# A change to a kernel

A Trainium2 kernel in raw Bass. Each change is traced through the code before it is run; then its result is given, and at the end why.

## The inputs

From the reference program:

~~~python
kernel_name = 'mk_gnn_resnorm_d1_gnn_r8_4b4870'
~~~

The reference program's inputs, by name, type and shape:

~~~text
x: float32 [6250, 128]
src: int32 [200000]
dst: int32 [200000]
edge_type_32: int32 [200000]
node_type_16: int32 [6250]
L0_gnn_Wk: float32 [2, 16, 128, 128]
L0_gnn_Wq: float32 [2, 16, 128, 128]
L0_gnn_Wv: float32 [2, 16, 128, 128]
L0_gnn_Wa: float32 [2, 16, 128, 128]
L0_gnn_Watt: float32 [2, 8, 32, 16, 16]
L0_gnn_Wmsg: float32 [2, 8, 32, 16, 16]
L0_gnn_pri: float32 [2, 8, 32]
L0_gnn_skip: float32 [2, 16]
L0_gnn_ln_g: float32 [2, 128]
L0_gnn_ln_b: float32 [2, 128]
L0_gnn_ff_w: float32 [128, 128]
L0_gnn_ff_b: float32 [128]
~~~

## The kernel

This version passes the check below. Parts that the changes do not touch are left out, as marked.

~~~python
from contextlib import ExitStack
import numpy as np
import concourse.bass as bass
from concourse import mybir
F32 = mybir.dt.float32
BF16 = mybir.dt.bfloat16
I32 = mybir.dt.int32
ALU = mybir.AluOpType
ACT = mybir.ActivationFunctionType
AX = mybir.AxisListType.X
ds = bass.ds
P = 128
N, E, D = 6250, 200000, 128
H, HS, NT, RT, L = 8, 16, 16, 32, 2
# ... lines 15 to 17 left out
CT = 16
QT = CT // 4
# ... lines 20 to 27 left out
REC = D + H
ITEMS = NK + NT - 1
QDUMP = NPAD + P
TP = 8
# ... lines 32 to 34 left out
ONE = 1
# ... lines 36 to 38 left out
assert ET % GT == 0 and FULL == P - 1 and CT * H == P
def program(nc, x, src, dst, etype, ntype, Wk, Wq, Wv, Wa, Watt, Wmsg, pri, skip, ln_g, ln_b, ff_w, ff_b, out):
# ... lines 41 to 58 left out
    part_d = dram("part_d", (EP, REC))
    max_d = dram("max_d", (ET * H, 2))
# ... lines 61 to 71 left out
    before = sb(whole, "before", [P, P])
    lane = sb(whole, "lane", [P, P])
    lane_bf = sb(whole, "lane_bf", [P, P], BF16)
    part = sb(whole, "part", [P, 1])
# ... lines 76 to 125 left out
    with nc.Block() as block:
# ... lines 127 to 129 left out
        def _(pool):
            pool.iota(lane[:], [[1, P]], base=0, channel_multiplier=0,
                      allow_small_or_imprecise_dtypes=True).then_inc(s_const, 1)
            pool.iota(part[:], [[0, 1]], base=0, channel_multiplier=1,
                      allow_small_or_imprecise_dtypes=True).then_inc(s_const, 1)
            pool.iota(iota_hp[:], [[1, CT], [0, H]], base=0, channel_multiplier=0,
# ... lines 136 to 158 left out
        def _(dve):
# ... lines 160 to 172 left out
            dve.tensor_scalar(ident[:], lane[:], part[:], None, ALU.is_equal)
            dve.tensor_scalar(before[:], lane[:], part[:], None, ALU.is_gt)
            dve.tensor_scalar(pad_info[:, 0:1], part[0:NPAD - N, :], float(N), None, ALU.add)
            dve.tensor_copy(lane_bf[:], lane[:])
            dve.tensor_scalar(spread[:], iota_hp[0:CT, :], part[0:CT, :], -BIG, ALU.is_equal, ALU.mult).then_inc(s_dve, 1)
# ... lines 178 to 221 left out
    turn_ps = ps(st, "turn_ps", [P, 2, 512])
    by_tile = lambda a: a.rearrange("(g t) -> t g", t=GT)
    with nc.Block() as block:
# ... lines 225 to 259 left out
        def _(dve):
            dve.wait_ge(s_load, 64)
            dve.wait_ge(s_i, 1)
            dve.tensor_tensor(local_g[:], rank_g[:], rank_g[:, :, 0:1].broadcast_to([GT, NG, P]), ALU.subtract).then_inc(s_dve, 1)
# ... lines 264 to 270 left out
            dve.tensor_scalar(single_g[:], local_g[:, :, P - 1], 0.0, None, ALU.is_equal).then_inc(s_ready, 1)
# ... lines 272 to 276 left out
            dve.tensor_tensor(hot_high[:], lane[0:GT, 0:NK].unsqueeze(1).broadcast_to([GT, NG, NK]),
                              high[:].unsqueeze(2).broadcast_to([GT, NG, NK]), ALU.is_equal)
            dve.tensor_tensor(hot_low[:], lane[0:GT, :].unsqueeze(1).broadcast_to([GT, NG, P]),
                              low[:].unsqueeze(2).broadcast_to([GT, NG, P]), ALU.is_equal).then_inc(s_dve, 1)
            dve.wait_ge(s_span, 48)
            dve.tensor_tensor(move_c[:], span_c[:, 0, 0:1].broadcast_to([NCH, CT]), span_c[:, 0, :], ALU.subtract)
# ... lines 283 to 289 left out
            dve.tensor_tensor(window_bf[:], rank_g[:], base_g[:].unsqueeze(2).broadcast_to([GT, NG, P]), ALU.subtract).then_inc(s_win, 1)
        @block.scalar
        def _(act):
            for g in range(NG):
                act.wait_ge(s_pe, g + 1)
                act.copy(local_c[:, g * GT:(g + 1) * GT], turn_ps[:, g % 2, 0:GT])
                act.copy(row_c[:, g * GT:(g + 1) * GT], turn_ps[:, g % 2, GT:2 * GT]).then_inc(s_act, 1)
        @block.tensor
        def _(pe):
            pe.wait_ge(s_load, 64)
            pe.wait_ge(s_dve, 1)
            for g in range(NG):
                if g >= 2:
                    pe.wait_ge(s_act, g - 1)
                for i, tile in enumerate((local_g, row_g)):
                    last = pe.transpose(turn_ps[:, g % 2, i * GT:(i + 1) * GT], tile[:, g, :], ident[0:GT, 0:GT])
# ... lines 306 to 336 left out
    with nc.Block() as block:
# ... lines 338 to 362 left out
        def _(sp):
# ... lines 364 to 366 left out
            sp.dma_start(types[:, 0:N], ntype.rearrange("(a n) -> a n", a=1).broadcast_to([NT, N])).then_inc(s_load, 16)
# ... lines 368 to 370 left out
        def _(dve):
# ... lines 372 to 386 left out
            dve.tensor_scalar(is_type[:], types[:], part[0:NT, :], None, ALU.is_equal).then_inc(s_dve, 1)
# ... lines 388 to 398 left out
            dve.tensor_tensor(off[:, 3:4], off[:, 2:3], part[0:NT, :], ALU.add).then_inc(s_dve, 1)
# ... lines 400 to 407 left out
            dve.tensor_tensor(edges[:, :, 0, :], edges[:, :, 0, :], info[:, :, 0:1].broadcast_to([P, NK, P]), ALU.is_equal)
# ... lines 409 to 448 left out
    def project(tag, source, weight, result, cols, typed=True, sync=None, gpsimd=None):
# ... lines 450 to 458 left out
        with nc.Block() as block:
# ... lines 460 to 467 left out
            def stage_round(act, i):
                for b in range(U):
# ... lines 470 to 472 left out
                    act.copy(stage[:, b, :], source[:, ds(k, 1), :].rearrange("p a d -> p (a d)")).then_inc(s_stage, 1)
            def copy_round(act, i):
                act.wait_ge(s_turn, i * U + U)
                act.wait_ge(s_prod, ONE + i * U)
                act.copy(turned[:], stage_ps[:, 0:U, :]).then_inc(s_turned, 1)
            @block.scalar
            def _(act):
                act.sem_inc(s_prod, ONE)
# ... lines 481 to 507 left out
            def _(dve):
                dve.memset(mask[:], 0.0).then_inc(s_free, 3)
                with dve.Fori(0, rounds) as i:
                    for b in range(U):
                        n = i * U + b
                        if not typed:
                            dve.wait_ge(s_prod, ONE + n + 1)
# ... lines 515 to 520 left out
                        dve.tensor_tensor(mask[:, b:b + 1], type_c[:, ds(k, 1)], item_tc[:, ds(n, 1)], ALU.is_equal).then_inc(s_mask, 1)
                        dve.wait_ge(s_prod, ONE + n + 1)
# ... lines 523 to 534 left out
    def norm_rows(dve, s, count, s_square, s_root, rows, square, mean, var, finish):
        def wide(a, ks):
            return a[:, ks].unsqueeze(2).broadcast_to([P, ks.stop - ks.start, D])
# ... lines 538 to 560 left out
    with nc.Fori(0, L) as l:
# ... lines 562 to 586 left out
        def load_edge_w(sp):
            for h in range(H):
                sp.dma_start(pri_c[h * HS:(h + 1) * HS, :], pri[ds(l, 1), h, :].broadcast_to([HS, RT])).then_inc(s_ew, 16)
            for i, w in enumerate((Watt, Wmsg)):
                for h in range(H):
                    rows = slice(h * HS, (h + 1) * HS)
                    cols = slice(h * HS % HALF, h * HS % HALF + HS)
                    sp.dma_start(edge_w[rows, i, :, cols], w[ds(l, 1), h, :, :, :].rearrange("a t i o -> i (a t) o")
                                 ).then_inc(s_ew, 16)
            sp.wait_ge(s_ew, 16 * 3 * H)
# ... lines 597 to 616 left out
        with nc.Block() as block:
# ... lines 618 to 628 left out
            def _(pool):
                for s in (s_kc, s_vc):
                    pool.sem_inc(s, ONE)
                with pool.Fori(0, NK // TU) as i:
                    for j in range(TU):
                        pool.wait_ge(s_row, i * TU + j + 1)
                        for q in range(NPC):
                            n = (i * TU + j) * NPC + q
                            pool.wait_ge(s_kc, ONE + (n + 1) * 2)
                            pool.wait_ge(s_vc, ONE + (n + 1) * 2)
# ... lines 639 to 659 left out
            def _(pe):
                pe.wait_ge(s_stage, 1)
                turn(pe, 0)
                with pe.Fori(0, NK // TU) as i:
                    for j in range(TU):
                        n = i * TU + j
                        pe.wait_ge(s_turned, n + 1)
                        for g in range(RT // TG):
# ... lines 668 to 670 left out
                            ts = slice(g // 2 * TP, (g // 2 + 1) * TP)
                            pe.wait_ge(s_scaled, g // 2 + 1)
                            for a, (bank, s, s_copied) in enumerate(((k_ps, s_k, s_kc), (v_ps, s_v, s_vc))):
                                rows = half_of(a, g)
                                if g >= 2:
                                    pe.wait_ge(s_copied, ONE + n * (RT // TG) + g - 1)
                                else:
                                    pe.wait_ge(s_copied, ONE + n * (RT // TG))
                                pe.matmul(bank[:, g % 2, :], kv_t[rows, slot[j], a, :],
                                          edge_w[rows, a, ts, :].rearrange("p t o -> p (t o)"),
                                          start=True, stop=True).then_inc(s, 1)
            def fill(eng, copy, a, n, g, bank, s, s_copied):
# ... lines 683 to 686 left out
                copy(piece[:, q, :, a * D + rows.start:a * D + rows.stop],
                     bank[:, g % 2, :].rearrange("p (t o) -> p t o", t=TP)).then_inc(s_copied, 1)
            @block.vector
            def _(dve):
                dve.wait_ge(s_turn, 1)
                dve.tensor_copy(kv_t[:, 0], kvt_ps[:, 0]).then_inc(s_turned, 1)
                for q in range(NPC):
                    ts = slice(q * TP, (q + 1) * TP)
                    dve.scalar_tensor_tensor(edge_w[:, 0, ts], edge_w[:, 0, ts], HS ** -0.5,
                                             pri_c[:, ts].unsqueeze(2).broadcast_to([P, TP, HALF]), ALU.mult, ALU.mult).then_inc(s_scaled, 1)
# ... lines 697 to 705 left out
            def _(act):
                act.copy(kv_in[:, 0, :], qkv[:, 0, D:3 * D]).then_inc(s_stage, 1)
                with act.Fori(0, NK // TU) as i:
                    for j in range(TU):
                        n = i * TU + j
                        act.copy(row_s[:, j, :], piece_i[:, ds(n, 1), :].rearrange("p a q -> p (a q)")).then_inc(s_row, 1)
                        act.copy(kv_in[:, slot[j + 1], :], qkv[:, ds(n + 1, 1), D:3 * D].rearrange("p a f -> p (a f)")
                                 ).then_inc(s_stage, 1)
                        for g in range(RT // TG):
                            fill(act, act.copy, 1, n, g, v_ps, s_v, s_vc)
# ... lines 716 to 721 left out
        local_b = sb(st, "local_b", [P, 2, CT * P], BF16)
        flag = sb(st, "flag", [CT, 2, 2, P])
        of_rank = sb(st, "of_rank", [P, 2, CT, P])
        to_rank = sb(st, "to_rank", [P, 2, CT, P])
        kq = sb(st, "kq", [P, CT, D])
        score = sb(st, "score", [P, P])
        score_t = sb(st, "score_t", [P, P])
        run_max = sb(st, "run_max", [P, P])
        rank_max = sb(st, "rank_max", [P, P])
        below = sb(st, "below", [P, P])
        prob_t = sb(st, "prob_t", [P, P])
        ends_max = sb(st, "ends_max", [P, 2, 2])
        pv = sb(st, "pv", [P, 2, CT, REC])
        sums = sb(st, "sums", [P, 2, CT, REC])
        UB = 3
        batches = [(a, min(a + UB, CT)) for a in range(0, CT, UB)]
        qe_ps = ps(st, "qe_ps", [P, CT * D])
        turn_ps = ps(st, "turn_ps", [P, 4, P])
        sum_ps = ps(st, "sum_ps", [P, 3, 512])
        with nc.Block() as block:
            two = lambda n: [sem(f"e_{n}{b}") for b in range(2)]
            (s_idx, s_q, s_loc, s_flag, s_of, s_to, s_qe, s_kq, s_score, s_turn, s_turned, s_scan, s_below, s_exp,
             s_prob, s_pcol, s_used, s_ends, s_endsd, s_out, s_go) = (two(n) for n in (
                 "idx", "q", "loc", "flag", "of", "to", "qe", "kq", "score", "turn", "turned", "scan", "below",
                 "exp", "prob", "pcol", "used", "ends", "endsd", "out", "go"))
            s_win = sem("e_win")
            s_kv = [[sem(f"e_kv{b}{q}") for q in range(4)] for b in range(2)]
            s_pv = [[sem(f"e_pv{b}{q}") for q in range(4)] for b in range(2)]
            s_sum = [sem(f"e_sum{k}") for k in range(3)]
            s_sumc = [sem(f"e_sumc{k}") for k in range(3)]
            fwd_d = start_d[0:EP].rearrange("(c t e) -> c t e", t=CT, e=P)
            rev_d = start_d[1:EP + 1].rearrange("(c t e) -> c t e", t=CT, e=P)
            loc_d = local_d.rearrange("(c a n) -> c a n", a=1, n=CT * P)
            out_d = part_d.rearrange("(j c t) f -> c j t f", t=CT, j=P)
            ends_d = max_d.rearrange("(c p) k -> c p k", p=P)
            @block.gpsimd
            def _(pool):
                for s in (*s_turn, *s_used, *s_endsd, *s_out, *s_sumc, *(s for quarters in s_pv for s in quarters)):
                    pool.sem_inc(s, ONE)
                with pool.Fori(0, NCH // 2) as i:
                    for b in range(2):
                        pool.wait_ge(s_idx[b], i + 1)
                        pool.sem_inc(s_go[0], 1)
                        for t in range(CT):
                            if t % QT == 0:
                                pool.wait_ge(s_pv[b][t // QT], ONE + i)
                                pool.sem_inc(s_go[0], 1)
                            pool.indirect_dma_start(out=kv_e[:, b, t, :], out_offset=None, in_=table_d,
                                                    in_offset=bass.IndirectOffsetOnAxis(ap=row_s[:, b, t:t + 1], axis=0)
                                                    ).then_inc(s_kv[b][t // QT], 16)
            def kvs(eng, b, q, i):
                eng.wait_ge(s_kv[b][q], l * (NCH // 2 * 16 * QT) + (i + 1) * 16 * QT)
            def load_ranks(sp, c, b, i, first=False):
                if not first:
                    sp.wait_ge(s_qe[b], i * 4)
                sp.dma_start(local_b[:, b, :], loc_d[ds(c, 1), 0, :].broadcast_to([P, CT * P])).then_inc(s_loc[b], 16)
                slow = sp.value_load(slow_r[0:1, ds(c, 1)], min_val=0, max_val=1)
                with sp.If(slow == 0):
                    r = sp.value_load(first_r[0:1, ds(c * CT, 1)], min_val=0, max_val=NPAD)
                    sp.dma_start(q_w[:, b, 0, :], q_d[ds(r, P), :]).then_inc(s_q[b], 16)
                with sp.Else():
                    for t in range(CT):
                        r = sp.value_load(first_r[0:1, ds(c * CT + t, 1)], min_val=0, max_val=NPAD)
                        sp.dma_start(q_w[:, b, t, :], q_d[ds(r, P), :]).then_inc(s_win, 16)
                    sp.wait_ge(s_win, 16 * CT)
                    sp.sem_clear(s_win)
                    sp.sem_inc(s_q[b], 16)
            @block.sync
            def _(sp):
                for b in range(2):
                    load_ranks(sp, b, b, 0, first=True)
                with sp.Fori(0, NCH // 2) as i:
                    for b in range(2):
                        c = i * 2 + b
                        sp.wait_ge(s_turn[b], ONE + i)
                        sp.sem_inc(s_go[1], 1)
                        for d, rows in ((0, fwd_d), (1, rev_d)):
                            sp.dma_start(flag[:, b, d, :], rows[ds(c, 1), :, :].rearrange("a t e -> t (a e)")).then_inc(s_flag[b], 16)
                        load_ranks(sp, c + 2, b, i + 1)
                for b in range(2):
# ... lines 802 to 810 stand in the diff
                                  local_c[:, ds(c * CT + q * QT, QT)].unsqueeze(2).broadcast_to([P, QT, P]), ALU.is_equal
                                  ).then_inc(s_to[b], 1)
            @block.vector
            def _(dve):
                for b in range(2):
                    spread_ranks(dve, b, b, 0)
                for q in range(4):
                    place_edges(dve, 0, 0, 0, q)
                with dve.Fori(0, NCH // 2) as i:
                    for b in range(2):
                        c = i * 2 + b
                        for q in range(4):
                            ts = slice(q * QT, (q + 1) * QT)
                            dve.wait_ge(s_qe[b], i * 4 + q + 1)
                            kvs(dve, b, q, i)
                            dve.tensor_tensor(kq[:, ts], kv_e[:, b, ts, 0:D], qe_ps[:, q * QT * D:(q + 1) * QT * D].rearrange(
                                "p (t f) -> p t f", t=QT), ALU.mult).then_inc(s_kq[b], 1)
                            dve.wait_ge(s_kq[b], i * 4 + q + 1)
                            dve.tensor_reduce(score[:, q * QT * H:(q + 1) * QT * H], kq[:, ts].rearrange("p t (h d) -> p (t h) d", h=H),
                                              AX, ALU.add).then_inc(s_score[b], 1)
                            if q in (1, 2):
                                place_edges(dve, c + 1, 1 - b, i + b, 2 * q - 2)
                                place_edges(dve, c + 1, 1 - b, i + b, 2 * q - 1)
                        dve.wait_ge(s_turned[b], i + 1)
                        dve.tensor_tensor_scan(run_max[:], turn_ps[:, 1, :], score_t[:], -BIG, ALU.add, ALU.max).then_inc(s_scan[b], 1)
                        dve.wait_ge(s_scan[b], i * 2 + 1)
                        dve.tensor_tensor_scan(rank_max[:, ::-1], turn_ps[:, 2, ::-1], run_max[:, ::-1], -BIG, ALU.add, ALU.max
                                               ).then_inc(s_scan[b], 1)
# ... lines 839 to 850 stand in the diff
                for b in range(2):
                    act.copy(row_s[:, b, :], row_c[:, b * CT:(b + 1) * CT]).then_inc(s_idx[b], 1)
                with act.Fori(0, NCH // 2) as i:
                    for b in range(2):
                        c = i * 2 + b
                        for q in range(4):
                            kvs(act, b, q, i)
                        act.copy(row_s[:, b, :], row_c[:, ds((c + 2) * CT, CT)]).then_inc(s_idx[b], 1)
                        act.wait_ge(s_turn[b], ONE + i + 1)
                        act.copy(score_t[:], turn_ps[:, 0, :]).then_inc(s_turned[b], 1)
                        act.wait_ge(s_below[b], i + 1)
                        act.activation(prob_t[:], below[:], ACT.Exp).then_inc(s_exp[b], 1)
                        act.wait_ge(s_endsd[b], ONE + i * 16)
# ... lines 864 to 872 stand in the diff
                                act.wait_ge(s_used[b], ONE + i + 1)
                            elif n % 3 == 2:
                                act.wait_ge(s_sum[2], c + 1)
                            else:
                                act.wait_ge(s_sum[n % 3], c * 2 + n // 3 + 1)
                            last = act.copy(sums[:, b, t0:t1, :], sum_ps[:, n % 3, 0:(t1 - t0) * REC].rearrange("p (t f) -> p t f", f=REC)
                                            ).then_inc(s_sumc[n % 3], 1)
                        for k in range(3):
                            act.wait_ge(s_sumc[k], ONE + c * 2 + 2)
                        act.dma_start(out_d[ds(c, 1), :, :, :].rearrange("a j t f -> j (a t) f"), sums[:, b]).then_inc(s_out[b], 16)
                for b in range(2):
                    act.wait_ge(s_out[b], ONE + NCH // 2 * 16)
                    act.wait_ge(s_endsd[b], ONE + NCH // 2 * 16)
            def spread_q(pe, slow, b, q, i):
                for t in range(q * QT, (q + 1) * QT):
                    rows = q_w[:, b, 0, :] if t == 0 else q_w[:, b, ds(slow * t, 1), :].rearrange("p a f -> p (a f)")
                    last = pe.matmul(qe_ps[:, t * D:(t + 1) * D], of_rank[:, b, t, :], rows, start=True, stop=True)
                last.then_inc(s_qe[b], 1)
            @block.tensor
            def _(pe):
                slow = pe.value_load(slow_r[0:1, 0:1], min_val=0, max_val=1)
                pe.wait_ge(s_q[0], 16)
                pe.wait_ge(s_of[0], 4)
                for q in range(4):
                    spread_q(pe, slow, 0, q, 0)
                with pe.Fori(0, NCH // 2) as i:
                    for b in range(2):
                        c = i * 2 + b
                        slow = pe.value_load(slow_r[0:1, ds(c + 1, 1)], min_val=0, max_val=1)
                        pe.wait_ge(s_q[1 - b], (i + b + 1) * 16)
                        pe.wait_ge(s_of[1 - b], (i + b + 1) * 4)
                        for q in range(3):
                            pe.wait_ge(s_kq[b], i * 4 + q + 1)
                            spread_q(pe, slow, 1 - b, q, i + b)
                        pe.wait_ge(s_score[b], (i + 1) * 4)
                        pe.transpose(turn_ps[:, 0, :], score[:], ident[:])
                        pe.wait_ge(s_flag[b], (i + 1) * 32)
                        for d in range(2):
                            last = pe.matmul(turn_ps[:, 1 + d, :], spread[:], flag[:, b, d, :], start=True, stop=True)
                        last.then_inc(s_turn[b], 1)
                        spread_q(pe, slow, 1 - b, 3, i + b)
                        pe.wait_ge(s_exp[b], i + 1)
                        pe.transpose(turn_ps[:, 3, :], prob_t[:], ident[:]).then_inc(s_prob[b], 1)
                        pe.wait_ge(s_to[b], (i + 1) * 4)
                        pe.wait_ge(s_pcol[b], i + 1)
                        for n, (t0, t1) in enumerate(batches):
                            pe.wait_ge(s_pv[b][(t1 - 1) // QT], ONE + i + 1)
                            pe.wait_ge(s_sumc[n % 3], ONE + c * 2 + n // 3)
                            for t in range(t0, t1):
                                last = pe.matmul(sum_ps[:, n % 3, (t - t0) * REC:(t - t0 + 1) * REC], to_rank[:, b, t, :],
                                                 pv[:, b, t, :], start=True, stop=True)
                            last.then_inc(s_sum[n % 3] if n < len(batches) - 1 else s_used[b], 1)
        st.close()
        st = ExitStack()
        part_f = sb(st, "part_f", [GT, NG, REC])
        part_l = sb(st, "part_l", [GT, NG, REC])
        part_m = sb(st, "part_m", [GT, NG, 2 * H])
        wide = sb(st, "wide", [GT, NG, 4, D])
        cont_b = sb(st, "cont_b", [P, ET])
        through = sb(st, "through", [P, ET])
        into = sb(st, "into", [P, ET])
        turned = [sb(st, "tile_" + n, [P, ET]) for n in ("fo", "lo", "fs", "ls", "fm", "lm")]
        fo, lo, fs, ls, fm, lm = turned
        max_t = sb(st, "max_t", [P, ET + 1])
        out_t = sb(st, "out_t", [P, ET + 1])
        sum_t = sb(st, "sum_t", [P, ET + 1])
        tile_ps = ps(st, "tile_ps", [P, 2, 2, 512])
        back_ps = ps(st, "back_ps", [P, 2, 512])
        with nc.Block() as block:
            s_load, s_last, s_wide, s_turn, s_copy, s_v, s_exp, s_back, s_rec, s_out = (
                sem("c_" + n) for n in ("load", "last", "wide", "turn", "copy", "dve", "exp", "back", "rec", "out"))
            @block.gpsimd
            def _(pool):
                for g in range(NG):
                    pool.indirect_dma_start(out=part_l[:, g, :], out_offset=None, in_=part_d,
                                            in_offset=bass.IndirectOffsetOnAxis(ap=last_i[0:GT, g:g + 1], axis=0)).then_inc(s_last, 16)
            first_rows = part_d[0:ET, :].rearrange("(g t) f -> t g f", t=GT)
            @block.sync
            def _(sp):
                sp.dma_start(part_f[:], first_rows).then_inc(s_load, 16)
                sp.dma_start(part_m[:], max_d.rearrange("(g t h) k -> t g (h k)", t=GT, h=H)).then_inc(s_load, 16)
                for tile, array in ((cont_b, cont_d), (through, single_d)):
                    sp.dma_start(tile[:], array.rearrange("(a n) -> a n", a=1).broadcast_to([P, ET])).then_inc(s_load, 16)
# ... lines 956 to 975 left out
            def _(act):
                for g in range(NG):
                    act.wait_ge(s_turn, g + 1)
                    for i, row in enumerate(turned):
                        last = act.copy(row[:, g * GT:(g + 1) * GT], tile_ps[:, g % 2, i // 4, i % 4 * GT:(i % 4 + 1) * GT])
# ... lines 981 to 985 left out
            def _(dve):
# ... lines 987 to 989 left out
                for g in range(NG):
                    for j, a in enumerate((part_f[:, g, D:REC], part_l[:, g, D:REC], pm[:, g, :, 0], pm[:, g, :, 1])):
                        last = dve.tensor_copy(wide[:, g, j, :].rearrange("t (h d) -> t h d", h=H),
                                               a.unsqueeze(2).broadcast_to([GT, H, HS]))
# ... lines 994 to 1031 left out
                for g in range(NG):
                    dve.wait_ge(s_back, g + 1)
                    dve.tensor_copy(part_f[:, g, 0:D], back_ps[0:GT, g % 2, 0:D])
                    dve.tensor_copy(part_f[:, g, D:REC], back_ps[0:GT, g % 2, D:2 * D:HS]).then_inc(s_rec, 1)
        st.close()
        st = ExitStack()
        agg = sb(st, "agg", [P, NK, REC])
# ... lines 1039 to 1041 left out
        inv = sb(st, "inv", [P, NK, H])
# ... lines 1043 to 1047 left out
        with nc.Block() as block:
# ... lines 1049 to 1051 left out
            def _(sp):
                with sp.Fori(0, NT) as t:
                    sp.dma_start(w_a[:, ds(t, 1), :], Wa.rearrange("l t i o -> i (l t) o")[:, ds(l * NT + t, 1), :]).then_inc(s_w, 16)
                sp.dma_start(skip_b[:], skip[ds(l, 1), :].broadcast_to([P, NT])).then_inc(s_w, 16)
                sp.dma_start(scale_b[:, 0, :], ln_g[ds(l, 1), :].broadcast_to([P, D])).then_inc(s_w, 16)
                sp.dma_start(scale_b[:, 1, :], ln_b[ds(l, 1), :].broadcast_to([P, D])).then_inc(s_w, 16)
# ... lines 1058 to 1068 left out
            def _(dve):
                dve.memset(lin[:], 0.0)
                dve.tensor_tensor(hot[:], lane[:, 0:NT].unsqueeze(1).broadcast_to([P, NK, NT]),
                                  type_c[:].unsqueeze(2).broadcast_to([P, NK, NT]), ALU.is_equal)
# ... lines 1073 to 1077 left out
                dve.tensor_tensor(hot[:], hot[:], skip_b[:].unsqueeze(1).broadcast_to([P, NK, NT]), ALU.mult).then_inc(s_v, 1)
                dve.wait_ge(s_v, 3)
                dve.tensor_reduce(alpha[:], hot[:], AX, ALU.add)
                for g in range(NK // AG):
                    ks = slice(g * AG, (g + 1) * AG)
                    dve.wait_ge(s_agg[g], l * (16 * AG) + 16 * AG)
                    dve.tensor_scalar(inv[:, ks], agg[:, ks, D:REC], 1e-30, None, ALU.max).then_inc(s_v, 1)
# ... lines 1085 to 1087 left out
                    dve.tensor_tensor(inv[:, ks], inv[:, ks], busy_c[:, ks].unsqueeze(2).broadcast_to([P, AG, H]), ALU.mult).then_inc(s_v, 1)
                    dve.wait_ge(s_v, 6 + g * 3)
                    dve.tensor_tensor(hag[:, ks].rearrange("p k (h d) -> p k h d", h=H),
                                      agg[:, ks, 0:D].rearrange("p k (h d) -> p k h d", h=H),
                                      inv[:, ks].unsqueeze(3).broadcast_to([P, AG, H, HS]), ALU.mult)
        project("pa", hag, w_a, lin, D)
        with nc.Block() as block:
# ... lines 1095 to 1102 left out
            def _(dve):
                for n, ks in enumerate(HALVES):
# ... lines 1105 to 1114 left out
                    dve.tensor_tensor(lin[:, ks], lin[:, ks],
                                      alpha[:, ks].unsqueeze(2).broadcast_to([P, ks.stop - ks.start, D]), ALU.mult).then_inc(s_v, 1)
                    dve.wait_ge(s_v, c + 5)
                    dve.tensor_tensor(h_sb[:, ks], lin[:, ks], h_sb[:, ks], ALU.add).then_inc(s_v, 1)
                def scale_shift(ks, count):
                    over_k = lambda a: a.unsqueeze(1).broadcast_to([P, ks.stop - ks.start, D])
# ... lines 1121 to 1134 left out
    with nc.Block() as block:
        s_w = sem("f_w")
        @block.sync
        def _(sp):
            sp.dma_start(w_f[:], ff_w).then_inc(s_w, 16)
            sp.dma_start(b_f[:], ff_b.rearrange("(a d) -> a d", a=1).broadcast_to([P, D])).then_inc(s_w, 16)
# ... lines 1141 to 1152 left out
    with nc.Block() as block:
# ... lines 1154 to 1159 left out
        def _(dve):
            for n, ks in enumerate(HALVES):
                dve.tensor_tensor(y[:, ks], y[:, ks], x_s[:, ks], ALU.add).then_inc(s_v, 1)
                dve.wait_ge(s_v, 2 * n + 1)
                dve.tensor_tensor(y[:, ks], y[:, ks], b_f[:].unsqueeze(1).broadcast_to([P, ks.stop - ks.start, D]), ALU.add).then_inc(s_v, 1)
# ... lines 1165 to 1193 left out
~~~

## The check

Each version is built for the chip and then run in the instruction-level simulator with its race detector on. The run must end, and the outputs must be finite and agree with the reference within bounds. A version can fail by a data race, a semaphore race, a deadlock, NaN or inf, wrong values, a read of memory that it has not written, or a refusal by the build. The simulator fills memory that was never written with NaN and refuses most reads of bytes that still belong to an earlier tile.

## Change 1, to the kernel above

~~~diff
--- before.py
+++ after.py
@@ -802,9 +802,8 @@
                     sp.wait_ge(s_q[b], (NCH // 2 + 1) * 16)
             def spread_ranks(dve, c, b, i):
                 dve.wait_ge(s_loc[b], (i + 1) * 16)
-                for q in range(4):
-                    dve.tensor_scalar(of_rank[:, b, q * QT:(q + 1) * QT, :].rearrange("p t e -> p (t e)"),
-                                      local_b[:, b, q * QT * P:(q + 1) * QT * P], part[:], None, ALU.is_equal).then_inc(s_of[b], 1)
+                dve.tensor_scalar(of_rank[:, b].rearrange("p t e -> p (t e)"), local_b[:, b, :], part[:], None,
+                                  ALU.is_equal).then_inc(s_of[b], 4)
             def place_edges(dve, c, b, i, q):
                 dve.wait_ge(s_used[b], ONE + i)
                 dve.tensor_tensor(to_rank[:, b, q * QT:(q + 1) * QT], lane[:].unsqueeze(1).broadcast_to([P, QT, P]),
@@ -839,12 +838,15 @@
                         dve.wait_ge(s_scan[b], i * 2 + 2)
                         dve.tensor_tensor(below[:], score_t[:], rank_max[:], ALU.subtract).then_inc(s_below[b], 1)
                         spread_ranks(dve, c + 2, b, i + 1)
-                        dve.wait_ge(s_pcol[b], i + 1)
+                        dve.wait_ge(s_used[b], ONE + i)
+                        dve.wait_ge(s_prob[b], i + 1)
+                        dve.tensor_copy(pv[:, b, :, D:REC], turn_ps[:, 3, :].rearrange("p (t h) -> p t h", t=CT)).then_inc(s_pcol[b], 1)
                         for q in range(4):
                             ts = slice(q * QT, (q + 1) * QT)
+                            prob = turn_ps[:, 3, q * QT * H:(q + 1) * QT * H].rearrange("p (t h) -> p t h", t=QT)
                             dve.tensor_tensor(pv[:, b, ts, 0:D].rearrange("p t (h d) -> p t h d", h=H),
                                               kv_e[:, b, ts, D:2 * D].rearrange("p t (h d) -> p t h d", h=H),
-                                              pv[:, b, ts, D:REC].unsqueeze(3).broadcast_to([P, QT, H, HS]),
+                                              prob.unsqueeze(3).broadcast_to([P, QT, H, HS]),
                                               ALU.mult).then_inc(s_pv[b][q], 1)
             @block.scalar
             def _(act):
@@ -864,9 +866,6 @@
                         act.copy(ends_max[:, b, :], rank_max[:, 0:P:P - 1]).then_inc(s_ends[b], 1)
                         act.wait_ge(s_ends[b], i + 1)
                         act.dma_start(ends_d[ds(c, 1), :, :].rearrange("a p k -> p (a k)"), ends_max[:, b, :]).then_inc(s_endsd[b], 16)
-                        act.wait_ge(s_prob[b], i + 1)
-                        act.wait_ge(s_used[b], ONE + i)
-                        act.copy(pv[:, b, :, D:REC], turn_ps[:, 3, :].rearrange("p (t h) -> p t h", t=CT)).then_inc(s_pcol[b], 1)
                         act.wait_ge(s_out[b], ONE + i * 16)
                         for n, (t0, t1) in enumerate(batches):
                             if n == len(batches) - 1:
~~~

### Trace

1. Hunks in order.
- `spread_ranks`: four quarter-width `tensor_scalar` instructions, each `.then_inc(s_of[b], 1)`, become one over `of_rank[:, b]` and `local_b[:, b, :]` with `.then_inc(s_of[b], 4)`.
- DVE loop: `wait_ge(s_pcol[b], i + 1)` goes. In its place come waits on `s_used[b]` and `s_prob[b]`, and a `tensor_copy` from `turn_ps[:, 3, :]` to `pv[:, b, :, D:REC]` that increments `s_pcol[b]`. The four multiplies read `prob` from `turn_ps[:, 3, ...]` instead of from `pv`.
- ACT loop: the waits on `s_prob[b]` and `s_used[b]`, and the copy with `s_pcol[b]`, go.

2. Shapes of the wide compare. CT is 16, so `of_rank[:, b]` is [128, 16, 128], contiguous, and merges to [128, 2048]. `local_b[:, b, :]` is [128, CT*P] = [128, 2048] in BF16. The scalar `part[:]` is [128, 1]. The old quarters covered q*512 to q*512+512 for q = 0..3, the same 2048 columns. All operands are in SBUF and start at partition 0.

3. Can one increment of 4 serve every wait on `s_of`? The waits are `pe.wait_ge(s_of[0], 4)` and `pe.wait_ge(s_of[1 - b], (i + b + 1) * 4)`. The prologue gives both semaphores 4. At i=0, b=0 the wait is s_of[1] >= 4; at i=0, b=1 it is s_of[0] >= 8, met by `spread_ranks(dve, c + 2, b, i + 1)` at b=0. In a middle trip i=5, b=1 needs s_of[0] >= 28, and the prologue plus trips 0 to 5 have given 7*4 = 28. The last trip follows the same formula. No wait uses an intermediate value. An increment above 1 on a DVE instruction already stands in the kernel: `dve.memset(mask[:], 0.0).then_inc(s_free, 3)`.

4. May the wide write overtake PE reads of `of_rank[b]`, or a reload overtake its read of `local_b[b]`? Before the write for c+2, DVE has passed `wait_ge(s_qe[b], i * 4 + q + 1)` at q=3, so all 16 matmuls on the old contents are complete. The reload waits for `s_qe[b]` at (i+1)*4, and those matmuls began only after `s_of[b]` reached (i+1)*4, carried by the compare's own completion. Both directions are ordered.

5. Legality of the new DVE operands. `turn_ps` is [P, 4, P], and H = 8, so CT*H = 128 fills `turn_ps[:, 3, :]`. Quarter q takes columns q*32 to q*32+32, split t=4, h=8, then broadcast over HS = 16; partition plus three free dims matches the `kv_e` view [P, 4, 8, 16]. Each multiply has one PSUM tensor input and one SBUF input; the Trainium skill's PSUM page allows at most one tensor input from PSUM. The output is SBUF. The copy also has one PSUM input.

6. Does `turn_ps[:, 3, :]` hold the probabilities when DVE reads it? The writer is `pe.transpose(turn_ps[:, 3, :], prob_t[:], ident[:]).then_inc(s_prob[b], 1)`. At i=0 DVE waits for 1, at i=5 for 6. The increment rides on the transpose, so the data is complete.

7. Is there a bank conflict on `turn_ps`? It is 4*128*4 = 2048 bytes, one bank, so any PE write during the longer DVE reading would collide. After the prob transpose PE waits for `s_pcol[b]`, then for `s_pv[b][(t1 - 1) // QT]`. The last batch is (15, 16), quarter 3, whose increment is on the last multiply. Only then can PE reach the next chunk's `pe.transpose(turn_ps[:, 0, :], ...)`. The matmuls in between target `sum_ps`, another three banks, and `qe_ps`, another four.

8. What of ACT in that bank? Its sole remaining read is `act.copy(score_t[:], turn_ps[:, 0, :])`. It completes with `s_turned[b]`, on which DVE waits before its scans. The next such copy waits for the next `s_turn`, after PE has passed step 7's waits.

9. Does writing `pv[:, b, :, D:REC]` from DVE overrun PE reads of chunk c-2? DVE waits `s_used[b]` >= ONE + i. With ONE = 1: at i=0 the value 1 comes from the pool's `sem_inc`; at i=1 the value 2 comes from the last matmul of the previous use. The 0:D writes follow the same wait. The multiplies no longer read `pv`, so the copy creates no same-engine read-after-write. PE's D:REC read is covered by `pe.wait_ge(s_pcol[b], i + 1)`.

10. What did the removed ACT `s_prob` wait protect? `prob_t` is rewritten by the next Exp while PE may still be reading it. The Exp waits for `s_below` of the next chunk, which DVE produces only after `dve.wait_ge(s_prob[b], i + 1)` of this one. That chain covers the buffer.

11. What did DVE's removed `s_pcol` wait protect? Two ACT reads preceded that increment.
- `below`, read by Exp: DVE now waits `s_prob[b]`, and PE issued that transpose after `s_exp[b]`, attached to Exp. Ordered.
- `rank_max`, read by `act.copy(ends_max...)`: `s_prob` does not cover this, since the copy comes after Exp. The next write to `rank_max` follows DVE's wait on the next chunk's `s_turned`. ACT increments that only after `act.wait_ge(s_ends[b], i + 1)`, which needs the copy complete. Ordered, by a longer chain.

12. And the removed ACT `s_used` wait? The `sums` writes keep `s_out[b]`, and reads of `sum_ps` keep `s_sum` and `s_used[b]` at ONE + i + 1. PE reuse of each bank keeps `s_sumc`. Nothing else leaned on it.

13. Is there a cycle? DVE at `s_prob` needs PE, which needs `s_exp`, which needs ACT past `s_below`, already posted. PE then needs `s_pcol` and `s_pv` from DVE, and `s_to[b]` at (i+1)*4, posted during the previous chunk (the prologue for c=0). ACT waits on `s_endsd`, its own DMA two chunks back, and on sums from PE. DVE's wait `s_used[b]` >= ONE + i concerns chunk c-2, which needs earlier ACT work and DVE's own earlier increments. No cycle.

14. Can a wait be met by a later increment? The next `s_prob[b]` and `s_used[b]` increments require `s_pcol[b]` = i+1, issued after the DVE waits. The next `s_of[b]` increment follows `s_qe[b]`, hence PE's wait. The helper `sem` and its resets are left out; the totals per pass are unchanged for every semaphore.

15. Values: the multiply uses the same probabilities straight from PSUM, and `pv` is declared without a dtype like the other tiles here, while BF16 tiles name theirs. The riskiest new access is the multiplies reading the shared `turn_ps` bank, closed by `pe.wait_ge(s_pv[b][(t1 - 1) // QT], ONE + i + 1)`; next is `rank_max`, closed by `act.wait_ge(s_ends[b], i + 1)` ahead of the next `s_turned`. The forecast is that the version passes.

Verdict before the run: it passes the check (chance of passing: 93 in 100).

### Result

The version passed the check.

## Why change 1 passed

A near version failed with a data race:

~~~text
PsumBankConflict: PSUM bank conflict (core 0): Activation READ(turn_ps_) and the earlier DVE READ(turn_ps_) both use PSUM bank 4, partitions 0-31, and nothing orders them: the earlier instruction is DVE instruction #691 and engine Activation is only synchronized with DVE instructions through #686.
Prior Instruction I-5671 : DVE TensorTensor out=[dt.float32@pv_set+1632:[[4352, 128], [136, 4], [1, 128]]] in=[dt.float32@kv_e_set+3200:[[8192, 128], [256, 4], [1, 128]], dt.float32@turn_ps__set+480:[[512, 128], [1, 32], [0, 16]]] op=AluOpType.mult  update:S[e_pv03]++1
[cut]
~~~

From that version to this one:

~~~diff
--- before.py
+++ after.py
@@ -841,4 +841,5 @@
                         dve.wait_ge(s_used[b], ONE + i)
                         dve.wait_ge(s_prob[b], i + 1)
+                        dve.tensor_copy(pv[:, b, :, D:REC], turn_ps[:, 3, :].rearrange("p (t h) -> p t h", t=CT)).then_inc(s_pcol[b], 1)
                         for q in range(4):
                             ts = slice(q * QT, (q + 1) * QT)
@@ -866,7 +867,4 @@
                         act.wait_ge(s_ends[b], i + 1)
                         act.dma_start(ends_d[ds(c, 1), :, :].rearrange("a p k -> p (a k)"), ends_max[:, b, :]).then_inc(s_endsd[b], 16)
-                        act.wait_ge(s_prob[b], i + 1)
-                        act.wait_ge(s_used[b], ONE + i)
-                        act.copy(pv[:, b, :, D:REC], turn_ps[:, 3, :].rearrange("p (t h) -> p t h", t=CT)).then_inc(s_pcol[b], 1)
                         act.wait_ge(s_out[b], ONE + i * 16)
                         for n, (t0, t1) in enumerate(batches):
~~~

The rule, stated by the Trainium skill's PSUM page and enforced by the message, is that two different engines may not touch one bank and quadrant unordered, reads against reads included. `turn_ps` is 4*128*4 = 2048 bytes per partition, exactly one bank.

In the near version DVE multiplied straight from `turn_ps[:, 3, ...]` after `dve.wait_ge(s_prob[b], i + 1)`. ACT, released by its own `act.wait_ge(s_prob[b], i + 1)`, ran `act.copy(pv[:, b, :, D:REC], turn_ps[:, 3, :]...)`. Neither waited for the other. The message shows the DVE TensorTensor incrementing `e_pv03` against an Activation READ of `turn_ps_`, bank 4. The Activation instruction's text is cut, so that copy is the likely partner.

Here DVE makes the copy, and the three ACT lines are gone. Both reads of the probabilities sit on one engine. ACT's only remaining read of the bank is `act.copy(score_t[:], turn_ps[:, 0, :])`. It runs after `s_turn`, which PE increments only after passing `pe.wait_ge(s_pv[b][(t1 - 1) // QT], ONE + i + 1)` for quarters 0 to 3 of the previous chunk. In the original kernel DVE read `pv` instead of PSUM, after `dve.wait_ge(s_pcol[b], i + 1)`.

On a chip. No chip run of this version is shown, and a pass in the simulator leaves that open.

The trace in hindsight. The forecast was right. Steps 7 and 8 decided it: one 2048-byte bank, PE held by `s_pv`, and ACT left with a single read of slot 0, ordered before the scans and after the previous chunk's multiplies. Recounted: the batches end in quarters 0, 1, 2, 2, 3, 3, so every quarter is waited for; `s_of[0]` reaches 28 at i=5, b=1. Step 14 touches the `sem` helper, which is left out, and rests only on unchanged totals. The pass settles, for the simulator, the longer `rank_max` chain of step 11 and the absence of a cycle in step 13.

To carry over. When a consumer is moved to read PSUM directly, list every other engine's access to that bank, reads included, and find the semaphore that orders each pair. Here moving the copy to the same engine removed the unordered pair.
